# Final layer-3 output group split into two token pairs, across the tensor, vector and store streams

A Trainium2 kernel in raw Bass, reviewed for correctness before it was run.

## The reference

~~~python
import numpy as np
import jax
import jax.numpy as jnp
def _softmax(x, axis=-1):
    return jax.nn.softmax(x, axis=axis)
def _gelu(x):
    return jax.nn.gelu(x, approximate=True)
def _silu(x):
    return jax.nn.silu(x)
def _sigmoid(x):
    return jax.nn.sigmoid(x)
def _layernorm(x, axis=-1, eps=1e-05):
    m = jnp.mean(x, axis=axis, keepdims=True)
    v = jnp.var(x, axis=axis, keepdims=True)
    return (x - m) / jnp.sqrt(v + eps)
def _scatter_add(tgt, idx, src, axis=0):
    return tgt.at[idx].add(src)
def _segment_sum(src, seg, n):
    return jax.ops.segment_sum(src, seg, n)
kernel_name = 'mk_cond_resid_d4_seqx_r8_2746ee'
def setup_inputs(seed: int=0):
    np.random.seed(seed)
    _w = jnp.asarray
    def _rec_inputs():
        import jax
        import jax.numpy as jnp
        _rk = jax.random.key(seed)
        x = 7.22e-05 + 1 * jax.random.normal(jax.random.fold_in(_rk, 1), (8, 128, 512), jnp.float32)
        _lenS = 128 - jax.random.randint(jax.random.fold_in(_rk, 7), (8,), 0, max(1, 128 // 4) + 1, jnp.int32)
        _lenS2 = 128 - jax.random.randint(jax.random.fold_in(_rk, 8), (8,), 0, max(1, 128 // 4) + 1, jnp.int32)
        itok_B_2_6 = jax.random.randint(jax.random.fold_in(_rk, 11), (8,), 2, 7, jnp.int32)
        itok_B_3_7 = jax.random.randint(jax.random.fold_in(_rk, 12), (8,), 3, 8, jnp.int32)
        itok_B_0_2 = jax.random.randint(jax.random.fold_in(_rk, 13), (8,), 0, 3, jnp.int32)
        itok_B_6_15 = jax.random.randint(jax.random.fold_in(_rk, 14), (8,), 6, 16, jnp.int32)
        return (x, itok_B_2_6, itok_B_3_7, itok_B_0_2, itok_B_6_15)
    x, itok_B_2_6, itok_B_3_7, itok_B_0_2, itok_B_6_15 = _rec_inputs()
    def _L0_cond_setup():
        import jax, jax.numpy as jnp
        import numpy as np
        B, N, H, F = (4, 64, 512, 1376)
        L, R, RANK = (1, 16, 16)
        SCALE = 0.5
        key = jax.random.key(seed)
        ks = jax.random.split(key, 12)
        nrm = lambda k, shape, fan: jax.random.normal(k, shape, jnp.float32) * fan ** (-0.5)
        inp = {'x': jax.random.normal(ks[0], (B, N, H), jnp.float32), 'W_gate': nrm(ks[1], (F, H), H), 'W_up': nrm(ks[2], (F, H), H), 'W_down': nrm(ks[3], (H, F), F), 'A_gate': nrm(ks[4], (L, R, RANK, H), H), 'B_gate': nrm(ks[5], (L, R, F, RANK), RANK), 'A_up': nrm(ks[6], (L, R, RANK, H), H), 'B_up': nrm(ks[7], (L, R, F, RANK), RANK), 'A_down': nrm(ks[8], (L, R, RANK, F), F), 'B_down': nrm(ks[9], (L, R, H, RANK), RANK), 'lora_indices': jax.random.randint(ks[10], (B,), 0, R), 'layer_idx': 0}
        return inp
    _L0_cond_all = _L0_cond_setup()
    _L0_cond_in = {k: v for k, v in _L0_cond_all.items() if k in ('W_gate', 'W_up', 'W_down', 'A_gate', 'B_gate', 'A_up', 'B_up', 'A_down', 'B_down')}
    del _L0_cond_all
    def _L1_cond_setup():
        import jax, jax.numpy as jnp
        import numpy as np
        RANK = 16
        ALPHA = 16.0
        SCALING = ALPHA / RANK
        N_ADAPTERS = 8
        IN_F = 512
        OUT_F = 512
        BATCH = 4
        SEQ = 256
        key = jax.random.key(seed)
        kx, ka, kb, ki = jax.random.split(key, 4)
        x = jax.random.normal(kx, (BATCH, SEQ, IN_F), dtype=jnp.float32)
        A = jax.random.normal(ka, (N_ADAPTERS, OUT_F, RANK), dtype=jnp.float32) * 0.02
        B = jax.random.normal(kb, (N_ADAPTERS, RANK, IN_F), dtype=jnp.float32) * 0.02
        adapter_ids = jax.random.randint(ki, (BATCH,), 0, N_ADAPTERS, dtype=jnp.int32)
        return {'x': x, 'A': A, 'B': B, 'adapter_ids': adapter_ids}
    _L1_cond_all = _L1_cond_setup()
    _L1_cond_in = {k: v for k, v in _L1_cond_all.items() if k in ('A', 'B')}
    del _L1_cond_all
    def _L2_cond_setup():
        import jax, jax.numpy as jnp
        import numpy as np
        B, S, D_IN, D_OUT = (4, 256, 512, 512)
        R, NUM_LABELERS = (32, 5)
        LORA_SCALING = 16 / 32
        key = jax.random.key(seed)
        k1, k2, k3, k4, k5 = jax.random.split(key, 5)
        x = jax.random.normal(k1, (B, S, D_IN), dtype=jnp.float32)
        labeler_index = jax.random.randint(k2, (B,), 0, NUM_LABELERS, dtype=jnp.int64)
        W = jax.random.normal(k3, (D_OUT, D_IN), dtype=jnp.float32) * 0.02
        lora_A = jax.random.normal(k4, (NUM_LABELERS, D_IN, R), dtype=jnp.float32) * 0.02
        lora_B_w = jax.random.normal(k5, (D_OUT, R), dtype=jnp.float32) * 0.02
        return {'x': x, 'labeler_index': labeler_index, 'W': W, 'lora_A': lora_A, 'lora_B_w': lora_B_w}
    _L2_cond_all = _L2_cond_setup()
    _L2_cond_in = {k: v for k, v in _L2_cond_all.items() if k in ('W', 'lora_A', 'lora_B_w')}
    del _L2_cond_all
    def _L3_cond_setup():
        import jax, jax.numpy as jnp
        import numpy as np
        B, S, D_IN, D_OUT = (4, 256, 512, 512)
        RANK, MAX_LORAS = (16, 32)
        key = jax.random.key(seed)
        ks = jax.random.split(key, 6)
        x = jax.random.normal(ks[0], (B, S, D_IN), dtype=jnp.float32)
        adapter_ids = jax.random.randint(ks[1], (B,), 0, MAX_LORAS)
        base_weight = jax.random.normal(ks[2], (D_OUT, D_IN), dtype=jnp.float32) * D_IN ** (-0.5)
        base_bias = jax.random.normal(ks[3], (D_OUT,), dtype=jnp.float32) * 0.01
        lora_A_w = jax.random.normal(ks[4], (MAX_LORAS, RANK, D_IN), dtype=jnp.float32) * D_IN ** (-0.5)
        lora_B_w = jax.random.normal(ks[5], (MAX_LORAS, D_OUT, RANK), dtype=jnp.float32) * RANK ** (-0.5)
        return {'x': x, 'adapter_ids': adapter_ids, 'base_weight': base_weight, 'base_bias': base_bias, 'lora_A_w': lora_A_w, 'lora_B_w': lora_B_w}
    _L3_cond_all = _L3_cond_setup()
    _L3_cond_in = {k: v for k, v in _L3_cond_all.items() if k in ('base_weight', 'base_bias', 'lora_A_w', 'lora_B_w')}
    del _L3_cond_all
    return {'x': x, 'itok_B_2_6': itok_B_2_6, 'itok_B_3_7': itok_B_3_7, 'itok_B_0_2': itok_B_0_2, 'itok_B_6_15': itok_B_6_15, 'L0_cond_W_gate': _L0_cond_in['W_gate'], 'L0_cond_W_up': _L0_cond_in['W_up'], 'L0_cond_W_down': _L0_cond_in['W_down'], 'L0_cond_A_gate': _L0_cond_in['A_gate'], 'L0_cond_B_gate': _L0_cond_in['B_gate'], 'L0_cond_A_up': _L0_cond_in['A_up'], 'L0_cond_B_up': _L0_cond_in['B_up'], 'L0_cond_A_down': _L0_cond_in['A_down'], 'L0_cond_B_down': _L0_cond_in['B_down'], 'L1_cond_A': _L1_cond_in['A'], 'L1_cond_B': _L1_cond_in['B'], 'L2_cond_W': _L2_cond_in['W'], 'L2_cond_lora_A': _L2_cond_in['lora_A'], 'L2_cond_lora_B_w': _L2_cond_in['lora_B_w'], 'L3_cond_base_weight': _L3_cond_in['base_weight'], 'L3_cond_base_bias': _L3_cond_in['base_bias'], 'L3_cond_lora_A_w': _L3_cond_in['lora_A_w'], 'L3_cond_lora_B_w': _L3_cond_in['lora_B_w']}
def reference(x, itok_B_2_6, itok_B_3_7, itok_B_0_2, itok_B_6_15, L0_cond_W_gate, L0_cond_W_up, L0_cond_W_down, L0_cond_A_gate, L0_cond_B_gate, L0_cond_A_up, L0_cond_B_up, L0_cond_A_down, L0_cond_B_down, L1_cond_A, L1_cond_B, L2_cond_W, L2_cond_lora_A, L2_cond_lora_B_w, L3_cond_base_weight, L3_cond_base_bias, L3_cond_lora_A_w, L3_cond_lora_B_w):
    import jax
    import jax.numpy as jnp
    def _L0_cond_ref(x, W_gate, W_up, W_down, A_gate, B_gate, A_up, B_up, A_down, B_down, lora_indices, layer_idx):
        import jax, jax.numpy as jnp
        import numpy as np
        B, N, H, F = (4, 64, 512, 1376)
        L, R, RANK = (1, 16, 16)
        SCALE = 0.5
        def lora_add(base, inp, A, B):
            Ab = A[layer_idx][lora_indices]
            Bb = B[layer_idx][lora_indices]
            t = jnp.einsum('bri,bni->bnr', Ab, inp)
            return base + jnp.einsum('bor,bnr->bno', Bb, t) * SCALE
        gate = lora_add(jnp.einsum('bnh,fh->bnf', x, W_gate), x, A_gate, B_gate)
        up = lora_add(jnp.einsum('bnh,fh->bnf', x, W_up), x, A_up, B_up)
        act = jax.nn.silu(gate) * up
        down = lora_add(jnp.einsum('bnf,hf->bnh', act, W_down), act, A_down, B_down)
        return down
    def _L1_cond_ref(x, A, B, adapter_ids):
        import jax, jax.numpy as jnp
        import numpy as np
        RANK = 16
        ALPHA = 16.0
        SCALING = ALPHA / RANK
        N_ADAPTERS = 8
        IN_F = 512
        OUT_F = 512
        BATCH = 4
        SEQ = 256
        B_sel = B[adapter_ids]
        A_sel = A[adapter_ids]
        Bx = jnp.einsum('bni,bri->bnr', x, B_sel)
        out = jnp.einsum('bnr,bor->bno', Bx, A_sel)
        return out * SCALING
    def _L2_cond_ref(x, labeler_index, W, lora_A, lora_B_w):
        import jax, jax.numpy as jnp
        import numpy as np
        B, S, D_IN, D_OUT = (4, 256, 512, 512)
        R, NUM_LABELERS = (32, 5)
        LORA_SCALING = 16 / 32
        base = jnp.einsum('bsi,oi->bso', x, W)
        labelers_A = lora_A[labeler_index]
        low = jnp.einsum('bsi,bir->bsr', x, labelers_A)
        delta = jnp.einsum('bsr,or->bso', low, lora_B_w) * LORA_SCALING
        return base + delta
    def _L3_cond_ref(x, adapter_ids, base_weight, base_bias, lora_A_w, lora_B_w):
        import jax, jax.numpy as jnp
        import numpy as np
        B, S, D_IN, D_OUT = (4, 256, 512, 512)
        RANK, MAX_LORAS = (16, 32)
        result = jnp.einsum('bsd,od->bso', x, base_weight) + base_bias
        A = lora_A_w[adapter_ids]
        Bw = lora_B_w[adapter_ids]
        h = jnp.einsum('bsd,brd->bsr', x, A)
        lora_out = jnp.einsum('bsr,bor->bso', h, Bw)
        result = result + lora_out
        return result.astype(x.dtype)
    x = x + _L0_cond_ref(x, L0_cond_W_gate, L0_cond_W_up, L0_cond_W_down, L0_cond_A_gate, L0_cond_B_gate, L0_cond_A_up, L0_cond_B_up, L0_cond_A_down, L0_cond_B_down, itok_B_2_6, 0)
    x = x + _L1_cond_ref(x, L1_cond_A, L1_cond_B, itok_B_3_7)
    x = x + _L2_cond_ref(x, itok_B_0_2, L2_cond_W, L2_cond_lora_A, L2_cond_lora_B_w)
    x = x + _L3_cond_ref(x, itok_B_6_15, L3_cond_base_weight, L3_cond_base_bias, L3_cond_lora_A_w, L3_cond_lora_B_w)
    return x
_drawn_inputs = setup_inputs
def setup_inputs(seed=0):
    import zlib
    import numpy as np
    out = dict(_drawn_inputs(seed))
    spreads = {}
    factors = {'L2_cond_lora_A': 2.713, 'L2_cond_lora_B_w': 2.72, 'L3_cond_base_bias': 8.0}
    for name, (base, spread) in spreads.items():
        noise = np.random.default_rng([zlib.crc32(name.encode()), seed]).standard_normal(out[name].shape)
        drawn = base * np.exp(spread * noise) if base else spread * noise
        out[name] = jnp.asarray(drawn.astype(out[name].dtype))
    for name, factor in factors.items():
        out[name] = (out[name] * factor).astype(out[name].dtype)
    return out
~~~

## The kernel before

This version passed the check below.

Parts that the change does not touch are left out, as marked.

~~~python
from contextlib import ExitStack
import concourse.bass as bass
from concourse import mybir
F32 = mybir.dt.float32
F32R = mybir.dt.float32r
ALU = mybir.AluOpType
ACT = mybir.ActivationFunctionType
DVE_ENGINE = mybir.EngineType.DVE
ACT_ENGINE = mybir.EngineType.Activation
PE_ENGINE = mybir.EngineType.PE
SP_ENGINE = mybir.EngineType.SP
POOL_ENGINE = mybir.EngineType.Pool
P = 128
BATCH, SEQ, HID, FFN = 8, 128, 512, 1376
TOK = BATCH * SEQ
KT = HID // P
FT = -(-FFN // P)
FPAD = FT * P
HALF = TOK // 2
PAIRS = BATCH // 2
PT = 2 * SEQ
RANK = 16
COPIES = 4
DOWN_TILES = KT * FT
PER_CHUNK = 8
CHUNK = PER_CHUNK * P
DOWN_CHUNKS = -(-DOWN_TILES // PER_CHUNK)
CHUNKS = FT + DOWN_CHUNKS
B_BLOCKS = FT + KT // 2
L0_SCALE, L2_SCALE = 0.5, 0.5
ADAPTERS = {"l0": 16, "l1": 8, "l2": 5, "l3": 32}
def lora_chain_kernel(nc, x_t, weights, indices, gu_a, up_b, down_a, l1_b, l1_a, l2_w, l2_a, l2_b,
                      l3_w, l3_a, l3_b, bias, row_signs, out):
    ctx = ExitStack()
    with ctx:
        def sb(name, shape, dt=F32):
            return ctx.enter_context(nc.sbuf_tensor(name, shape, dt))
        def sem(name):
            return ctx.enter_context(nc.semaphore(name))
# ... lines 40 to 86 left out
        banks = ctx.enter_context(nc.psum_tensor("banks", [P, 8, 512], F32))
# ... lines 88 to 129 left out
        LATE = {"l1_b": 1, "l1_a": 2, "l2_w": 3, "l2_a": 4, "l2_b": 5, "l3_w": 5 + KT,
                "l3_a": 5 + 2 * KT, "l3_b": 5 + 2 * KT + PAIRS}
        LOW_GATE_UP = range(1, 1 + PAIRS)
        LOW_DOWN = PAIRS + 1
        LOW_L1, LOW_L2, LOW_L3 = [[PAIRS + 2 + n for n in both] for both in ((0, 2), (1, 3), (4, 5))]
        DOWN, L1, L2, L3 = range(4)
        ORDER = [(DOWN, ht, h) for ht in range(KT - 1) for h in range(2)] + [(DOWN, KT - 1, 0)] + \
            [(L1, ht, 0) for ht in range(KT)] + [(DOWN, KT - 1, 1)] + [(L1, ht, 1) for ht in range(KT)] + \
            [(layer, ht, h) for layer in (L2, L3) for h in range(2) for ht in range(KT)]
        BANKS = [0, 1, 2, 3, 4, 0, 1] + [3, 4, 0, 1] + [2] + [4, 0, 1, 2] + [7, 3, 4, 0, 1, 2, 7, 3] + \
            [4, 0, 1, 2, 7, 3, 4, 0]
        PLACE = {g: n for n, g in enumerate(ORDER)}
        GU_A_BY_POOL = 4
        PIECES_BEFORE_A = 7
        LOW_BANK, L2_LOW_BANK = 5, 6
        def count(layer, ht, h):
            return PLACE[(layer, ht, h)] + 1
        def bank(layer, ht, h):
            return banks[:, BANKS[PLACE[(layer, ht, h)]], :]
        def bank_free(layer, ht, h):
            n = PLACE[(layer, ht, h)]
            return max([m + 1 for m in range(n) if BANKS[m] == BANKS[n]], default=0)
        def half_of(h):
            return slice(h * HALF, (h + 1) * HALF)
        def pair_of(pair):
            return slice(pair * PT, (pair + 1) * PT)
        def cols_view(cols):
            v = cols.rearrange("p (b r g) -> p b r g", r=RANK, g=COPIES)
            return v[:, :, :, 0:3], v[:, :, :, 3]
        def gate_up_values(pair):
            return (banks[:, 4 + pair, :].rearrange("p (w t) -> p w t", w=2),
                    t_rows[:, 2 * pair * PT:(2 * pair + 2) * PT].rearrange("p (w t) -> p w t", w=2))
        def l2_t(quarter, h, blk):
            return t_rows[32 * quarter:32 * quarter + 32, half_of(h)].rearrange(
                "p (a t) -> p a t", t=PT)[:, :, blk * SEQ:(blk + 1) * SEQ]
        def l2_low(row, blk):
            return banks[row:row + 32, L2_LOW_BANK, :].rearrange(
                "p (a t) -> p a t", t=PT)[:, :, blk * SEQ:(blk + 1) * SEQ]
        block = ctx.enter_context(nc.Block())
        def load_adapters(eng, engine_type, layer, name):
            at = layer * BATCH
            return nc.values_load_multi_w_load_instructions(
                indices[0:1, at:at + BATCH], engines=[engine_type], min_val=0,
                max_val=ADAPTERS[name] - 1)[1]
        def gather_rows(eng, table, adapter, raw, landed):
            for b in range(BATCH):
                src = table(adapter[b])
                rows = slice(64 * (b % 2), 64 * (b % 2) + 64)
                eng.dma_start(raw[rows, b // 2, :], src.unsqueeze(1).broadcast_to(
                    [RANK, COPIES, src.shape[-1]])).then_inc(landed, 16)
        def gather_cols(table, adapter, raw_of, landed, eng, batches=range(BATCH)):
            for b in batches:
                src = table[bass.ds(adapter[b], 1)]
                src = src.rearrange("a p k r -> (a p) k r") if len(src.shape) == 4 else \
                    src.rearrange("a p c -> (a p) c")
                eng.dma_start(raw_of(b), src).then_inc(landed, 16)
        def gu_a_raw_of(b):
            return gu_a_raw[:, b, :, :, :].rearrange("p w k r -> p (w k r)")
        @block.sync
        def _(sp):
            def x_piece(c):
                h, k = divmod(c, KT)
                sp.dma_start(x_res[:, k, half_of(h)], x_t[k, :, half_of(h)]).then_inc(x_piece_landed[c], 16)
            for k in range(KT):
                sp.dma_start(w_raw[:, 0, k * 256:(k + 1) * 256],
                             weights[0, :, k * 256:(k + 1) * 256]).then_inc(w_piece_landed[k], 16)
                x_piece(k)
            for c in range(KT, KT + 4):
                x_piece(c)
            sp.dma_start(w_raw[:, 1, :], weights[1]).then_inc(w_landed[1], 16)
            l0 = load_adapters(sp, SP_ENGINE, 0, "l0")
            def b_block(n):
                return lambda a: up_b[bass.ds(a, 1), n].rearrange("a r c -> (a r) c")
            for n in range(2):
                gather_rows(sp, b_block(n), l0, b_raw_at[n], b_landed[n])
            sp.wait_ge(piece_ready, KT)
            sp.dma_start(w_raw[:, 0, :], weights[2]).then_inc(w_landed[0], 16)
            with nc.Fori(0, (FT - 1) // 2, engines=[SP_ENGINE]) as i:
                for u in range(2):
                    sp.wait_ge(b_ready, 2 * i + (1 + u))
                    gather_rows(sp, lambda a: up_b[bass.ds(a, 1), bass.ds(2 * i + (2 + u), 1)].rearrange(
                        "a n r c -> (a n r) c"), l0, b_raw_at[u], b_landed[u])
                    sp.wait_ge(w_ready, 2 * i + (1 + u))
                    sp.dma_start(w_raw[:, (1 + u) % 2, :], weights[bass.ds(2 * i + (3 + u), 1)].rearrange(
                        "a p c -> (a p) c")).then_inc(w_landed[(1 + u) % 2], 16)
            sp.wait_ge(b_ready, B_BLOCKS - 2)
            gather_rows(sp, b_block(B_BLOCKS - 1), l0, b_raw_at[0], b_landed[0])
            for n in range(FT + 2, CHUNKS):
                sp.wait_ge(w_ready, n - 2)
                sp.dma_start(w_raw[:, n % 2, :], weights[n]).then_inc(w_landed[n % 2], 16)
                if n == FT + 2:
                    sp.wait_ge(act_ready, 2 * FT)
                    sp.wait_ge(b_ready, B_BLOCKS - 1)
                    sp.dma_start(silu_out[:, :], l2_w).then_inc(late_landed["l2_w"], 16)
                    sp.wait_ge(down_a_ready, FT)
                    sp.dma_start(l2_b_raw, l2_b).then_inc(late_landed["l2_b"], 16)
            sp.wait_ge(w_ready, CHUNKS - 1)
            sp.dma_start(w_raw[:, :, :].rearrange("p a b -> p (a b)"), l3_w).then_inc(
                late_landed["l3_w"], 16)
            for h in range(2):
                for ht in range(KT):
                    sp.wait_ge(x_summed, count(L3, ht, h))
                    sp.dma_start(out[ht, :, half_of(h)], x_res[:, ht, half_of(h)]).then_inc(out_stored, 16)
            sp.wait_ge(out_stored, 16 * 2 * KT)
        @block.gpsimd
        def _(pool):
            l0 = load_adapters(pool, POOL_ENGINE, 0, "l0")
            gather_cols(gu_a, l0, gu_a_raw_of, gu_a_landed[0], pool, range(GU_A_BY_POOL))
            pool.dma_start(sign_col[:, :], row_signs).then_inc(signs_landed, 16)
            pool.dma_start(bias_col[:, :], bias).then_inc(bias_landed, 16)
            gather_cols(down_a, l0, lambda b: down_a_raw[:, b, :, :].rearrange(
                "p f r -> p (f r)"), down_a_landed, pool)
            l1 = load_adapters(pool, POOL_ENGINE, 1, "l1")
            pool.wait_ge(gu_a_ready, 1)
            gather_rows(pool, lambda a: l1_a[bass.ds(a, 1)].rearrange("a r o -> (a r) o"), l1, l1_a_raw,
                        late_landed["l1_a"])
            pool.wait_ge(down_a_ready, FT)
            gather_cols(l1_b, l1, lambda b: l1_b_raw[:, b, :, :].rearrange("p k r -> p (k r)"),
                        late_landed["l1_b"], pool)
            l2 = load_adapters(pool, POOL_ENGINE, 2, "l2")
            pool.wait_ge(b_ready, B_BLOCKS)
            gather_cols(l2_a, l2, lambda b: l2_a_raw[:, :, b // 2, 32 * (b % 2):32 * (b % 2) + 32], late_landed["l2_a"], pool)
            l3 = load_adapters(pool, POOL_ENGINE, 3, "l3")
            pool.wait_ge(late_ready, LATE["l1_b"])
            gather_cols(l3_a, l3, lambda b: l3_a_raw[:, b, :, :].rearrange("p k r -> p (k r)"),
                        late_landed["l3_a"], pool)
            pool.wait_ge(late_ready, LATE["l1_a"])
            gather_rows(pool, lambda a: l3_b[bass.ds(a, 1)].rearrange("a r o -> (a r) o"), l3, l3_b_raw,
                        late_landed["l3_b"])
        @block.scalar
        def _(act):
            def hi(dst, src):
                return nc.scalar.activation(dst, src, ACT.Copy)
            def signed(dst, src, sign):
                return nc.scalar.activation(dst, src, ACT.Copy, scale=sign)
            act.wait_ge(scratch_zeroed, 1)
            nc.scalar.activation(scratch[:, :], scratch[:, :], ACT.Silu)
            l0 = load_adapters(act, ACT_ENGINE, 0, "l0")
            for c in range(2 * KT):
# ... lines 269 to 280 left out
                act.wait_ge(x_piece_landed[c], 16)
                hi(x_hl[:, 0, k, half_of(h)], x_res[:, k, half_of(h)]).then_inc(x_piece_hi, 1)
                if c < BATCH - GU_A_BY_POOL:
                    gather_cols(gu_a, l0, gu_a_raw_of, gu_a_landed[1], act, [GU_A_BY_POOL + c])
# ... lines 285 to 289 left out
            def down_a_split(ft, slot):
                his, _ = cols_view(down_a_cols[:, slot, :, :].rearrange("p a c -> p (a c)"))
                hi(his, down_a_raw[:, :, ft, :].unsqueeze(3).broadcast_to(
                    [P, BATCH, RANK, 3])).then_inc(down_a_hi, 1)
            def t_split(row_half, dst, src, sign):
                rows = slice(64 * row_half, 64 * row_half + 64)
                return signed(dst[rows], src[rows], sign[rows])
            def ffn_half(ft, h, step, first):
                act.wait_ge(gate_up_done, step + 1)
                if not first:
                    act.wait_ge(act_ready, step - 1)
                nc.scalar.activation(silu_out[:, half_of(h)], banks[:, 2 * h, :], ACT.Silu).then_inc(
                    silu_done, 1)
            def ffn_hi(ft, h, step):
                act.wait_ge(product_done, step + 1)
                hi(act_hl[:, ft, 0, half_of(h)], silu_out[:, half_of(h)]).then_inc(act_hi, 1)
            def weights_hi(slot, landed):
                act.wait_ge(w_landed[slot], landed)
# ... lines 308 to 324 left out
            with nc.Fori(0, (FT - 1) // 2, engines=[ACT_ENGINE]) as i:
                for u in range(2):
# ... lines 327 to 330 left out
                    for h in range(2):
# ... lines 332 to 346 left out
                        act.wait_ge(product_done, step + 1)
                        hi(act_at(h), silu_out[:, half_of(h)]).then_inc(act_hi, 1)
            weights_hi(0, 16 * (FT + 1) // 2)
            act.wait_ge(low_done, LOW_DOWN)
# ... lines 351 to 361 left out
            def x_hi_part(base, ht, h):
                act.wait_ge(x_summed, count(base, ht, h))
                dst = x3_hl if base == L2 else x_hl
                hi(dst[:, 0, ht, half_of(h)], x_res[:, ht, half_of(h)]).then_inc(x_hi, 1)
            def cols_hi(cols, raw):
                his, _ = cols_view(cols)
                return hi(his, raw.unsqueeze(3).broadcast_to([P, BATCH, RANK, 3]))
            def rows_signed(name, rows, raw, gathers):
                act.wait_ge(late_landed[name], 16 * gathers)
                signed(rows, raw, b_sign).then_inc(late_hi, 1)
            def matrix_hi(name, dst, raw):
                act.wait_ge(late_landed[name], 16)
                hi(dst[:, :, 0, :], raw).then_inc(late_hi, 1)
            def low_signed(event, h):
                act.wait_ge(low_done, event)
# ... lines 377 to 379 left out
                for r in range(2):
                    at = slice(r * SEQ, (r + 1) * SEQ)
                    t_split(r, dst[:, :, at], src[:, :, at], t_sign).then_inc(t_half_signed, 1)
            def l2_low_hi(event, h):
                act.wait_ge(low_done, event)
# ... lines 385 to 425 left out
            for ht in range(KT):
                x_hi_part(L1, ht, 1)
                hi(l3_w_hl[:, ht, 0, :], l3_w_raw[:, ht, :]).then_inc(late_hi, 1)
            act.wait_ge(late_landed["l3_a"], 16 * BATCH)
            act.wait_ge(late_landed["l3_b"], 16 * BATCH)
            for ht in range(KT):
# ... lines 432 to 434 left out
                cols_hi(l3_a_cols[ht], l3_a_raw[:, :, ht, :]).then_inc(late_hi, 1)
            act.wait_ge(group_done, count(L1, KT - 1, 1))
            for ht in range(KT):
                signed(l3_b_rows[:, ht, :], l3_b_raw[:, ht, :], b_sign).then_inc(late_hi, 1)
                if ht == KT - 1:
                    low_signed(LOW_L3[0], 0)
# ... lines 441 to 443 left out
        def _(dve):
            def lo(dst, src, hi_part):
                return nc.vector.tensor_tensor(dst, src, hi_part.bitcast(F32), ALU.subtract)
            def add_signed(rows, raw):
                return nc.vector.tensor_tensor(rows, raw, rows.bitcast(F32), ALU.add)
            nc.vector.memset(scratch[:, :], 0.0).then_inc(scratch_zeroed, 1)
            nc.vector.memset(zeros[:, :].bitcast(F32), 0.0).then_inc(zeros_set, 1)
            nc.vector.memset(t_rows[:, :].bitcast(F32), 0.0).then_inc(t_zeroed, 1)
            def cols_lo(cols, raw):
                his, los = cols_view(cols)
                return lo(los, raw, his[:, :, :, 0])
            for c in range(2 * KT):
                h, k = divmod(c, KT)
                if c == PIECES_BEFORE_A:
                    for n in range(2 * KT):
                        dve.wait_ge(gu_a_hi, n + 1)
                        last = cols_lo(gu_a_cols[:, n // KT, n % KT, :], gu_a_raw[:, :, n // KT, n % KT, :])
                    last.then_inc(gu_a_ready, 1)
                if h == 0:
                    dve.wait_ge(w_piece_hi, c + 1)
                    at = slice(k * 256, (k + 1) * 256)
                    lo(w_hl[:, 0, 1, at], w_raw[:, 0, at], w_hl[:, 0, 0, at])
                dve.wait_ge(x_piece_hi, c + 1)
                lo(x_hl[:, 1, k, half_of(h)], x_res[:, k, half_of(h)], x_hl[:, 0, k, half_of(h)]).then_inc(
                    piece_ready, 1)
            dve.wait_ge(signs_landed, 16)
            nc.vector.tensor_scalar(t_sign_half[:, :], t_sign, L0_SCALE, None, ALU.mult).then_inc(
                sign_scaled, 1)
            def b_block_add(n, slot):
                dve.wait_ge(b_signed, n + 1)
                add_signed(b_rows[:, slot, :, :], b_raw_at[slot]).then_inc(b_ready, 1)
            def t_add(rows, dst, src, scale):
                return nc.vector.scalar_tensor_tensor(out=dst[rows], in0=src[rows], scalar=scale,
                                                      in1=dst[rows].bitcast(F32), op0=ALU.mult,
                                                      op1=ALU.add)
            def weights_lo(slot, count, m=CHUNK):
                dve.wait_ge(w_hi, count)
                lo(w_hl[:, slot, 1, 0:m], w_raw[:, slot, 0:m], w_hl[:, slot, 0, 0:m]).then_inc(w_ready, 1)
            weights_lo(1, 1)
            b_block_add(0, 0)
            for pair in range(PAIRS):
                gu_low, gu_t = gate_up_values(pair)
                for r in range(2):
                    at = slice(r * SEQ, (r + 1) * SEQ)
                    dve.wait_ge(t_half_signed, 2 * pair + r + 1)
                    last = t_add(slice(64 * r, 64 * r + 64), gu_t[:, :, at], gu_low[:, :, at], L0_SCALE)
                last.then_inc(t_ready, 1)
            def product(h, step):
                dve.wait_ge(silu_done, step + 1)
                nc.vector.tensor_tensor(silu_out[:, half_of(h)], banks[:, 2 * h + 1, :],
                                        silu_out[:, half_of(h)], ALU.mult).then_inc(product_done, 1)
            for h in range(2):
                product(h, h)
                if h == 1:
                    b_block_add(1, 1)
                    dve.wait_ge(down_a_hi, 1)
                    cols_lo(down_a_cols[:, 0, :, :].rearrange("p a c -> p (a c)"),
                            down_a_raw[:, :, 0, :]).then_inc(down_a_ready, 1)
                dve.wait_ge(act_hi, h + 1)
                lo(act_hl[:, 0, 1, half_of(h)], silu_out[:, half_of(h)],
                   act_hl[:, 0, 0, half_of(h)]).then_inc(act_ready, 1)
            with nc.Fori(0, (FT - 1) // 2, engines=[DVE_ENGINE]) as i:
                for u in range(2):
                    ft, slot = 2 * i + (1 + u), (1 + u) % 2
                    ft_at = bass.ds(ft, 1)
                    for h in range(2):
                        step = 4 * i + (2 + 2 * u + h)
                        dve.wait_ge(silu_done, step + 1)
                        nc.vector.tensor_tensor(silu_out[:, half_of(h)], banks[:, 2 * h + 1, :],
                                                silu_out[:, half_of(h)], ALU.mult).then_inc(
                                                    product_done, 1)
                        if h == 0:
                            dve.wait_ge(w_hi, ft + 1)
                            lo(w_hl[:, 1 - slot, 1, :], w_raw[:, 1 - slot, :],
                               w_hl[:, 1 - slot, 0, :]).then_inc(w_ready, 1)
                        else:
                            dve.wait_ge(b_signed, ft + 2)
                            add_signed(b_rows[:, 1 - slot, :, :], b_raw_at[1 - slot]).then_inc(b_ready, 1)
                            dve.wait_ge(down_a_hi, ft + 1)
                            cols_lo(down_a_cols[:, slot, :, :].rearrange("p a c -> p (a c)"),
                                    down_a_raw[:, :, ft_at, :].rearrange(
                                        "p b f r -> p b (f r)")).then_inc(down_a_ready, 1)
                        dve.wait_ge(act_hi, step + 1)
                        lo(act_hl[:, ft_at, 1, half_of(h)].rearrange("p a t -> p (a t)"),
                           silu_out[:, half_of(h)],
                           act_hl[:, ft_at, 0, half_of(h)].rearrange("p a t -> p (a t)")).then_inc(
                               act_ready, 1)
            weights_lo(0, FT + 1)
            down_t = t_rows[:, 0:PAIRS * PT].rearrange("p (a t) -> p a t", t=PT)
            for r in range(2):
                at = slice(r * SEQ, (r + 1) * SEQ)
                dve.wait_ge(t_half_signed, 2 * (LOW_DOWN - 1) + r + 1)
                last = t_add(slice(64 * r, 64 * r + 64), down_t[:, :, at], banks[:, 4:8, at], L0_SCALE)
            last.then_inc(t_ready, 1)
            def down_chunk_lo(c):
                weights_lo((FT + c) % 2, FT + c, min(PER_CHUNK, DOWN_TILES - c * PER_CHUNK) * P)
            def x_sum(base, ht, h):
                dve.wait_ge(group_done, count(base, ht, h))
                nc.vector.tensor_tensor(x_res[:, ht, half_of(h)], bank(base, ht, h),
                                        x_res[:, ht, half_of(h)], ALU.add).then_inc(x_summed, 1)
            def x_lo_part(base, ht, h):
                dve.wait_ge(x_hi, count(base, ht, h))
                dst = x3_hl if base == L2 else x_hl
                lo(dst[:, 1, ht, half_of(h)], x_res[:, ht, half_of(h)],
                   dst[:, 0, ht, half_of(h)]).then_inc(x_ready, 1)
            def late(name):
                dve.wait_ge(late_hi, LATE[name])
            def x_groups(base, which):
                for i, (ht, h) in enumerate(which):
# ... lines 553 to 578 left out
            lo(l2_a_cols[:, :, :, 64:128], l2_a_raw, l2_a_cols[:, :, :, 0:64]).then_inc(late_ready, 1)
            def low_add(event, h):
                dst = t_rows[:, PAIRS * PT + h * HALF:PAIRS * PT + (h + 1) * HALF].rearrange(
                    "p (a t) -> p a t", t=PT)
                src = banks[:, LOW_BANK, :].rearrange("p (a t) -> p a t", t=PT)
                for r in range(2):
                    at = slice(r * SEQ, (r + 1) * SEQ)
                    dve.wait_ge(t_half_signed, 2 * (event - 1) + r + 1)
                    last = t_add(slice(64 * r, 64 * r + 64), dst[:, :, at], src[:, :, at], 1.0)
                last.then_inc(t_ready, 1)
            def l2_low_lo(event, h):
                dve.wait_ge(t_half_signed, 2 * event)
                for blk in range(2):
                    last = nc.vector.scalar_tensor_tensor(
                        out=l2_t(2, h, blk), in0=l2_low(32 * blk, blk), scalar=L2_SCALE,
                        in1=l2_t(blk, h, blk).bitcast(F32), op0=ALU.mult, op1=ALU.subtract)
                last.then_inc(t_ready, 1)
            low_add(LOW_L1[0], 0)
            late("l2_b")
            add_signed(l2_b_rows, l2_b_raw).then_inc(late_ready, 1)
            x_groups(L1, [(ht, 0) for ht in range(KT)])
            x_groups(DOWN, [(3, 1)])
            l2_low_lo(LOW_L2[0], 0)
            low_add(LOW_L1[1], 1)
            x_groups(L1, [(ht, 1) for ht in range(KT)])
            for ht in range(KT):
                x_sum(L2, ht, 0)
                dve.wait_ge(late_hi, LATE["l2_b"] + 1 + ht)
                lo(l3_w_hl[:, ht, 1, :], l3_w_raw[:, ht, :], l3_w_hl[:, ht, 0, :]).then_inc(late_ready, 1)
                x_lo_part(L2, ht, 0)
                if ht == 1:
                    l2_low_lo(LOW_L2[1], 1)
            for k in range(KT):
                dve.wait_ge(late_hi, LATE["l3_w"] + 1 + k)
                cols_lo(l3_a_cols[k], l3_a_raw[:, :, k, :]).then_inc(late_ready, 1)
            for ht in range(KT):
                x_sum(L2, ht, 1)
                dve.wait_ge(late_hi, LATE["l3_a"] + 1 + ht)
                add_signed(l3_b_rows[:, ht, :], l3_b_raw[:, ht, :]).then_inc(late_ready, 1)
                if ht == KT - 1:
                    low_add(LOW_L3[0], 0)
                x_lo_part(L2, ht, 1)
            dve.wait_ge(bias_landed, 16)
            for h in range(2):
                for ht in range(KT):
                    if (ht, h) == (2, 0):
                        low_add(LOW_L3[1], 1)
                    dve.wait_ge(group_done, count(L3, ht, h))
                    nc.vector.scalar_tensor_tensor(
                        out=x_res[:, ht, half_of(h)], in0=bank(L3, ht, h),
                        scalar=bias_col[:, ht:ht + 1], in1=x_res[:, ht, half_of(h)],
                        op0=ALU.add, op1=ALU.add).then_inc(x_summed, 1)
        @block.tensor
        def _(pe):
            def passes(dst, w_hi_tile, w_lo_tile, m_hi, m_lo, start, stop=False):
                nc.tensor.matmul(dst, w_hi_tile, m_hi, start=start, stop=False)
                nc.tensor.matmul(dst, w_hi_tile, m_lo, start=False, stop=False)
                return nc.tensor.matmul(dst, w_lo_tile, m_hi, start=False, stop=stop)
            def x_tile(k, h, s, x=x_hl):
                return x[:, s, k, half_of(h)]
            def gate_up_k(slot, k, h):
                for w in range(2):
                    at = slice((2 * k + w) * P, (2 * k + w + 1) * P)
                    passes(banks[:, 2 * h + w, :], w_hl[:, slot, 0, at], w_hl[:, slot, 1, at],
                           x_tile(k, h, 0), x_tile(k, h, 1), k == 0, k == KT - 1)
            def gate_up_low(slot, h):
                for w in range(2):
                    for pair in range(2 * h, 2 * h + 2):
                        c0 = (pair % 2) * PT
                        last = nc.tensor.matmul(banks[:, 2 * h + w, c0:c0 + PT],
                                                b_rows[:, slot, pair, w * P:(w + 1) * P],
                                                t_rows[:, (2 * pair + w) * PT:(2 * pair + w + 1) * PT],
                                                start=False, stop=True, skip_group_check=True)
                last.then_inc(gate_up_done, 1)
            def down_low(act_of, slot):
                for pair in range(PAIRS):
                    for s in range(2):
                        last = nc.tensor.matmul(banks[:, 4 + pair, 0:PT], down_a_cols[:, slot, pair, :],
                                                act_of(s, pair), start=False, stop=True,
                                                skip_group_check=True)
                return last
            def gu_low_cols(h):
                for pair in range(2 * h, 2 * h + 2):
                    for w in range(2):
                        for k in range(KT):
# ... lines 664 to 679 left out
            gu_low_cols(1)
            pe.wait_ge(t_ready, LOW_GATE_UP[PAIRS // 2 - 1])
            pe.wait_ge(b_ready, 1)
            gate_up_low(0, 0)
# ... lines 684 to 706 left out
            def down_tile(t, halves, freed=None):
# ... lines 708 to 713 left out
                for h in halves:
                    if k == 0 and ht < 2:
                        pe.wait_ge(product_done, 2 * FT - 1 + ht)
                    elif k == 0 and bank_free(DOWN, ht, h):
                        pe.wait_ge(x_summed, bank_free(DOWN, ht, h))
                    last = passes(bank(DOWN, ht, h), w_hl[:, slot, 0, cols], w_hl[:, slot, 1, cols],
                                  act_hl[:, k, 0, half_of(h)], act_hl[:, k, 1, half_of(h)], k == 0,
# ... lines 721 to 723 left out
            def low_rows(base, ht, h, rows_of, t_base):
                for pair in range(2 * h, 2 * h + 2):
                    c0 = (pair % 2) * PT
                    last = nc.tensor.matmul(bank(base, ht, h)[:, c0:c0 + PT], rows_of(pair),
                                            t_rows[:, t_base + pair * PT:t_base + (pair + 1) * PT],
                                            start=(base == L1 and pair % 2 == 0), stop=True,
                                            skip_group_check=True)
                last.then_inc(group_done, 1)
            def down_rows(ht, h):
                low_rows(DOWN, ht, h, lambda pair: b_rows[
                    :, (FT + ht // 2) % 2, pair, (ht % 2) * P:(ht % 2 + 1) * P], 0)
            for ht in range(KT - 1):
# ... lines 736 to 748 left out
                for h in range(2):
                    down_rows(ht, h)
            def low_cols(cols, h, x):
                for pair in range(2 * h, 2 * h + 2):
                    c0 = (pair % 2) * PT
# ... lines 754 to 761 left out
            def l1_groups(h):
                pe.wait_ge(t_ready, LOW_L1[h])
                for ht in range(KT):
                    pe.wait_ge(x_summed, bank_free(L1, ht, h))
                    low_rows(L1, ht, h, lambda pair: l1_a_rows[:, pair, ht * P:(ht + 1) * P], PAIRS * PT)
            for k in range(FT):
                down_tile((KT - 1) * FT + k, [0], act_tile_used)
            down_rows(KT - 1, 0)
            for k in range(FT):
                if k == 4:
                    pe.wait_ge(late_ready, LATE["l1_b"])
                    pe.wait_ge(x_ready, count(DOWN, KT - 1, 0))
                    low_cols(l1_b_cols, 0, x_hl)
                if k == 7:
# ... lines 776 to 779 left out
            def main(base, ht, h, w, x, tiles=range(KT)):
                cols = slice(ht * P, (ht + 1) * P)
                if tiles[0] == 0 and bank_free(base, ht, h):
                    pe.wait_ge(x_summed, bank_free(base, ht, h))
                for k in tiles:
                    passes(bank(base, ht, h), w[:, k, 0, cols], w[:, k, 1, cols],
                           x_tile(k, h, 0, x), x_tile(k, h, 1, x), k == 0, k == KT - 1)
            def l2_low_cols(h, tiles=range(KT)):
                for k in tiles:
                    pe.wait_ge(x_ready, count(L1, k, h))
                    for pair in range(2 * h, 2 * h + 2):
                        for s in range(2):
# ... lines 792 to 800 left out
            def l2_rows(ht, h):
                pe.wait_ge(t_ready, LOW_L2[h])
                nc.tensor.matmul(bank(L2, ht, h), l2_b_rows[:, ht * P:(ht + 1) * P],
                                 t_rows[:, half_of(h)], start=False, stop=True,
                                 skip_group_check=True).then_inc(group_done, 1)
            def l3_group(ht, h):
                main(L3, ht, h, l3_w_hl, x3_hl)
                pe.wait_ge(late_ready, LATE["l3_b"])
                pe.wait_ge(t_ready, LOW_L3[h])
                low_rows(L3, ht, h, lambda pair: l3_b_rows[:, pair, ht * P:(ht + 1) * P], PAIRS * PT)
            pe.wait_ge(late_ready, LATE["l2_a"])
            for k in range(KT):
                l2_low_cols(0, [k])
                l2_main(0, 0, [k])
                if k == 0:
                    l2_main(1, 0, [k])
            pe.wait_ge(x_ready, count(DOWN, KT - 1, 1))
            low_cols(l1_b_cols, 1, x_hl)
            l2_main(1, 0, range(1, KT))
            l1_groups(1)
            pe.wait_ge(late_ready, LATE["l2_b"])
            l2_rows(0, 0)
            l2_rows(1, 0)
            l2_main(2, 0)
            l2_rows(2, 0)
            l2_main(3, 0)
            l2_low_cols(1)
            l2_rows(3, 0)
            l2_main(0, 1)
            l2_main(1, 1)
            l2_rows(0, 1)
            l2_rows(1, 1)
            l2_main(2, 1)
            l2_rows(2, 1)
            l2_main(KT - 1, 1)
            l2_rows(KT - 1, 1)
            pe.wait_ge(late_ready, LATE["l3_a"])
            pe.wait_ge(x_ready, count(L2, KT - 1, 0))
            low_cols(l3_a_cols, 0, x3_hl)
            for ht in range(KT):
                l3_group(ht, 0)
                if ht == 1:
                    pe.wait_ge(x_ready, count(L2, KT - 1, 1))
                    low_cols(l3_a_cols, 1, x3_hl)
            for ht in range(KT):
                l3_group(ht, 1)
def kernel(**inputs):
    import numpy as np
    import concourse.bacc as bacc
    from concourse.bass_utils import run_bass_kernel_spmd
    a = {k: np.asarray(v) for k, v in inputs.items()}
    def pad_f(m, axis):
        widths = [(0, 0)] * m.ndim
        widths[axis] = (0, FPAD - FFN)
        return np.pad(m, widths)
    def cols_table(t):
        n, r, f = t.shape
        return t.reshape(n, r, f // P, P).transpose(0, 3, 2, 1)
    def gate_up_tiles(w):
        return pad_f(w, 0).reshape(FT, P, KT, P).transpose(0, 3, 2, 1)
    gu = np.stack([gate_up_tiles(a["L0_cond_W_gate"]), gate_up_tiles(a["L0_cond_W_up"])], 3)
    gu = gu.reshape(FT, P, CHUNK)
    down = pad_f(a["L0_cond_W_down"], 1).reshape(KT, P, FT, P).transpose(0, 2, 3, 1)
    down = np.pad(down.reshape(DOWN_TILES, P, P),
                  [(0, DOWN_CHUNKS * PER_CHUNK - DOWN_TILES), (0, 0), (0, 0)])
    down = down.reshape(DOWN_CHUNKS, PER_CHUNK, P, P).transpose(0, 2, 1, 3).reshape(DOWN_CHUNKS, P, CHUNK)
    def rows_ffn(t):
        return pad_f(t[0], 1).reshape(-1, FT, P, RANK).transpose(0, 1, 3, 2)
    up_b = np.stack([rows_ffn(a["L0_cond_B_gate"]), rows_ffn(a["L0_cond_B_up"])], 3)
    up_b = up_b.reshape(-1, FT, RANK, 2 * P)
    down_b = a["L0_cond_B_down"][0].reshape(-1, KT // 2, 2 * P, RANK).transpose(0, 1, 3, 2)
    def square(w):
        return w.T.reshape(KT, P, HID).transpose(1, 0, 2).reshape(P, KT * HID)
    sign = np.zeros((P, 3), np.float32)
    sign[2::4, 0] = -1.0
    sign[1::4, 1] = -1.0
    sign[P // 4:P // 2, 2] = -1.0
    data = {
        "x_t": a["x"].reshape(TOK, HID).T.reshape(KT, P, TOK),
        "weights": np.concatenate([gu, down], 0),
# ... lines 881 to 890 left out
        "l2_b": np.tile(a["L2_cond_lora_B_w"].T, (COPIES, 1)),
# ... lines 892 to 899 left out
    for name, v in data.items():
        arrays[name] = np.ascontiguousarray(v)
        args.append(nc.dram_tensor(name, v.shape, mybir.dt.from_np(v.dtype), kind="ExternalInput").ap())
    out_t = nc.dram_tensor("out_t", (KT, P, TOK), F32, kind="ExternalOutput").ap()
# ... lines 904 to 908 left out
~~~

## The change

The last group of the layer-3 projection, row tile `KT - 1` of the second token half, is computed as two 256-column pieces with one `group_done` increment each. The vector engine can then add bias and residual to the first piece, and the sync engine can store it, while the tensor engine is still working on the second. A shared list `OUT_PARTS` gives both consumers the same nine parts in the same order, which shortens the serial tail of the kernel.

~~~diff
--- before.py
+++ after.py
@@ -164,8 +164,11 @@
                 "p (a t) -> p a t", t=PT)[:, :, blk * SEQ:(blk + 1) * SEQ]
         def l2_low(row, blk):
             return banks[row:row + 32, L2_LOW_BANK, :].rearrange(
                 "p (a t) -> p a t", t=PT)[:, :, blk * SEQ:(blk + 1) * SEQ]
+        OUT_PARTS = [(ht, half_of(h)) for h in range(2) for ht in range(KT)][:-1] + \
+            [(KT - 1, pair_of(pair)) for pair in (PAIRS - 2, PAIRS - 1)]
+        FIRST_OUT = count(L3, 0, 0)
         block = ctx.enter_context(nc.Block())
         def load_adapters(eng, engine_type, layer, name):
             at = layer * BATCH
             return nc.values_load_multi_w_load_instructions(
@@ -225,13 +228,12 @@
                     sp.dma_start(l2_b_raw, l2_b).then_inc(late_landed["l2_b"], 16)
             sp.wait_ge(w_ready, CHUNKS - 1)
             sp.dma_start(w_raw[:, :, :].rearrange("p a b -> p (a b)"), l3_w).then_inc(
                 late_landed["l3_w"], 16)
-            for h in range(2):
-                for ht in range(KT):
-                    sp.wait_ge(x_summed, count(L3, ht, h))
-                    sp.dma_start(out[ht, :, half_of(h)], x_res[:, ht, half_of(h)]).then_inc(out_stored, 16)
-            sp.wait_ge(out_stored, 16 * 2 * KT)
+            for n, (ht, tokens) in enumerate(OUT_PARTS):
+                sp.wait_ge(x_summed, FIRST_OUT + n)
+                sp.dma_start(out[ht, :, tokens], x_res[:, ht, tokens]).then_inc(out_stored, 16)
+            sp.wait_ge(out_stored, 16 * len(OUT_PARTS))
         @block.gpsimd
         def _(pool):
             l0 = load_adapters(pool, POOL_ENGINE, 0, "l0")
             gather_cols(gu_a, l0, gu_a_raw_of, gu_a_landed[0], pool, range(GU_A_BY_POOL))
@@ -618,17 +620,17 @@
                 if ht == KT - 1:
                     low_add(LOW_L3[0], 0)
                 x_lo_part(L2, ht, 1)
             dve.wait_ge(bias_landed, 16)
-            for h in range(2):
-                for ht in range(KT):
-                    if (ht, h) == (2, 0):
-                        low_add(LOW_L3[1], 1)
-                    dve.wait_ge(group_done, count(L3, ht, h))
-                    nc.vector.scalar_tensor_tensor(
-                        out=x_res[:, ht, half_of(h)], in0=bank(L3, ht, h),
-                        scalar=bias_col[:, ht:ht + 1], in1=x_res[:, ht, half_of(h)],
-                        op0=ALU.add, op1=ALU.add).then_inc(x_summed, 1)
+            for n, (ht, tokens) in enumerate(OUT_PARTS):
+                h, c0 = divmod(tokens.start, HALF)
+                if (ht, h) == (2, 0):
+                    low_add(LOW_L3[1], 1)
+                dve.wait_ge(group_done, FIRST_OUT + n)
+                nc.vector.scalar_tensor_tensor(
+                    out=x_res[:, ht, tokens], in0=bank(L3, ht, h)[:, c0:c0 + tokens.stop - tokens.start],
+                    scalar=bias_col[:, ht:ht + 1], in1=x_res[:, ht, tokens],
+                    op0=ALU.add, op1=ALU.add).then_inc(x_summed, 1)
         @block.tensor
         def _(pe):
             def passes(dst, w_hi_tile, w_lo_tile, m_hi, m_lo, start, stop=False):
                 nc.tensor.matmul(dst, w_hi_tile, m_hi, start=start, stop=False)
@@ -841,10 +843,20 @@
                 l3_group(ht, 0)
                 if ht == 1:
                     pe.wait_ge(x_ready, count(L2, KT - 1, 1))
                     low_cols(l3_a_cols, 1, x3_hl)
-            for ht in range(KT):
+            for ht in range(KT - 1):
                 l3_group(ht, 1)
+            last_bank = bank(L3, KT - 1, 1)
+            cols = slice((KT - 1) * P, KT * P)
+            for pair in (PAIRS - 2, PAIRS - 1):
+                dst = last_bank[:, (pair % 2) * PT:(pair % 2 + 1) * PT]
+                for k in range(KT):
+                    passes(dst, l3_w_hl[:, k, 0, cols], l3_w_hl[:, k, 1, cols],
+                           x3_hl[:, 0, k, pair_of(pair)], x3_hl[:, 1, k, pair_of(pair)], k == 0)
+                nc.tensor.matmul(dst, l3_b_rows[:, pair, cols],
+                                 t_rows[:, (PAIRS + pair) * PT:(PAIRS + pair + 1) * PT],
+                                 start=False, stop=True).then_inc(group_done, 1)
 def kernel(**inputs):
     import numpy as np
     import concourse.bacc as bacc
     from concourse.bass_utils import run_bass_kernel_spmd
~~~

## The check

The check is the build for the chip, then a run in the instruction-level simulator with its race detector on. The run must end, and the outputs must be finite and agree with the reference within bounds. The ways it can end:

A. it passes
B. a data race: two accesses to the same memory (SBUF, PSUM or DRAM) that nothing orders, a PSUM bank conflict among them
C. a semaphore race: a wait that different increments can meet, or an increment or clear that is not ordered with a wait and can change what the wait sees
D. deadlock or hang: instructions wait on each other for ever, whether the build finds the cycle, the simulator stops, or the run times out
E. NaN or inf turns up in an output or on the way
F. wrong values: finite, but they differ from the reference by more than the check allows
G. a read of memory that was never written or still holds another tile's data, or an access out of bounds
H. the build refuses the kernel: no space, an operand or instruction that the hardware rules do not allow, or a check of the builder such as low-precision accumulation
I. the chip stops the program with an error

## The review, before the run

**Counts.** `ORDER` has 24 groups before layer 3, so `FIRST_OUT = count(L3, 0, 0)` is 25. `OUT_PARTS` holds seven full halves and two pairs, nine parts in all.
- The tensor engine raises `group_done` to 31 with seven `l3_group` calls, then to 32 and 33 with the two new closing matmuls.
- The vector engine waits for 25 to 33 and raises `x_summed` to 33.
- The sync engine waits for 25 to 33, issues nine stores and waits for 144. All of these match, and no wait lacks its increment.

**Indices.** `pair_of(2)` is 512:768 and `pair_of(3)` is 768:1024. `divmod(tokens.start, HALF)` gives (1, 0) and (1, 256), so `in0` is columns 0:256 and then 256:512 of the bank. On the tensor side `dst` uses the same two ranges. The `t_rows` offset `(PAIRS + pair) * PT` equals the old `PAIRS * PT + pair * PT`. `cols` and the weight slices are those that `main` used. `(ht, h) == (2, 0)` still holds exactly once, so `low_add(LOW_L3[1], 1)` runs once.

**The dropped bank wait.** `main` waited for `x_summed` to reach `bank_free`; the new block does not. Group (L3, 3, 1) is place 31, bank 0, last used by place 25, (L3, 1, 0), so 26 is needed. The explicit waits before it reach only 25, through place 30 on bank 4. However, `l3_group(0, 1)` waits for `t_ready` of 11. The vector engine raises that in `low_add(LOW_L3[1], 1)`, which stands after its sum of (1, 0). The in-order vector queue therefore closes this.

**Accumulation bits.** Each piece opens with `k == 0` as `start`. The second start clears the written-bits of the whole bank, including columns 0:256. The first piece already has its last matmul by then, and its data are not cleared. Each group opens and stops on one region, so the group check has no evident complaint. The sums are finite and correct if the accesses do not collide.

**Other reads.** `x3_hl` for the second half was awaited before `low_cols(l3_a_cols, 1, x3_hl)`. `l3_b_rows` and `t_rows` were awaited by earlier groups. The stores read `x_res` columns that no later vector instruction writes.

**Bank 0 during the tail.** This is the place to trust least. Both pieces lie in `last_bank = bank(L3, KT - 1, 1)`, which is bank 0, on all 128 partitions. After the first piece's `.then_inc(group_done, 1)` the tensor engine goes straight on to `pair = 3` and issues twelve passes and one low-rank matmul into columns 256:512. The same increment releases the vector engine's `dve.wait_ge(group_done, FIRST_OUT + n)` at 32. That engine then reads columns 0:256 of the same bank.

No semaphore orders that read against the thirteen writes. The tensor engine waits on nothing between the pairs. The vector read of 256 elements is much shorter than the thirteen matmuls, so the two overlap in time as well.

The bytes are disjoint, but that does not help. The Trainium skill, page "PSUM — Partial Sum Buffer", says that two engines on one bank and 32-partition quadrant collide even at disjoint columns. It reports wrong read data and a hardware error for a matmul write against a vector read.

The rest of the kernel avoids this. Gate and up use separate banks, layer groups signal only after the whole bank is written, and the low-rank splits other than layer 2's put the scalar and vector engines on different 64-row halves. The old last group also raised `group_done` only once, after both pairs. The new split is by columns, so all four quadrants are shared.

Putting the second pair in a bank already released, or holding its matmuls until the first part is summed, would remove the conflict. The remaining uncertainty is whether the race detector works by bank or only by bytes.

Chances: A 20%, B 70%, C 2%, D 1%, E 1%, F 2%, G 1%, H 2%, I 1%.

Forecast: B

## The result

The version failed with a data race.

~~~text
PsumBankConflict: PSUM bank conflict (core 0): DVE READ(banks) and the earlier PE WRITE(banks) both use PSUM bank 0, partitions 0-31, and nothing orders them: the earlier instruction is PE instruction #1410 and engine DVE is only synchronized with PE instructions through #1397. Two engines may not access one 2048-byte PSUM bank within the same 32-partition quadrant at the same time, reads included and whether or not their bytes overlap (here partitions 0-127 on PE and 0-127 on DVE): the bank is one single-ported RAM per partition and the hardware does not arbitrate. On trn2 the NEFF runs to completion and NRT reports TRAINIUM_NC_ERROR_TYPE_PSUM_COLLISION (NRT_EXEC_COMPLETED_WITH_ERR, code 1004), a colliding read can return corrupted data and a colliding Activation or DVE write is mostly dropped; measured for every pairing of a PE write, an Activation read or write and a DVE read or write in one block, clean across quadrants and across banks. Order the two with a semaphore wait, or put them on different banks. (neuron-cc's scheduler fences such pairs, in a pass concourse does not run; Tile serializes the accesses to each PSUM bank.)
Prior Instruction I-2829 :  PE Matmult out=[dt.float32@banks_set+256:[[4096, 128], [1, 256]]] in=[dt.float32r@t_rows_set+1792:[[2048, 128], [1, 256]], dt.float32r@act_hl_set+5504:[[22528, 128], [1, 128]]] start_tensor_calc=False stop_tensor_calc=True tile_size=(128, 128) tile_position=(0, 0)  update:S[group_done]++1
Current Instruction I-1701 : DVE TensorScalarPtr wait:S[group_done]>=32 out=[dt.float32@x_res_set+3584:[[4096, 128], [1, 256]]] in=[dt.float32@banks_set:[[4096, 128], [1, 256]], dt.float32@bias_col_set+3:[[4, 128], [1, 1]], dt.float32@x_res_set+3584:[[4096, 128], [1, 256]]] op0=AluOpType.add reverse0=False op1=AluOpType.add reverse1=False apply_transpose=False is_tensor_scalar_addr=False is_scalar_tensor_tensor=True is_tensor_tensor_scan=False negate_second_output=False  update:S[x_summed]++1
~~~

## The repair

A later version passed the same check. Against the failing version:

~~~diff
--- before.py
+++ after.py
@@ -162,18 +162,21 @@
         def l2_t(quarter, h, blk):
             return t_rows[32 * quarter:32 * quarter + 32, half_of(h)].rearrange(
                 "p (a t) -> p a t", t=PT)[:, :, blk * SEQ:(blk + 1) * SEQ]
         def l2_low(row, blk):
             return banks[row:row + 32, L2_LOW_BANK, :].rearrange(
                 "p (a t) -> p a t", t=PT)[:, :, blk * SEQ:(blk + 1) * SEQ]
         OUT_PARTS = [(ht, half_of(h)) for h in range(2) for ht in range(KT)][:-1] + \
             [(KT - 1, pair_of(pair)) for pair in (PAIRS - 2, PAIRS - 1)]
         FIRST_OUT = count(L3, 0, 0)
+        def out_bank(ht, tokens):
+            return banks[:, L2_LOW_BANK, :] if (ht, tokens) == OUT_PARTS[-1] else \
+                bank(L3, ht, tokens.start // HALF)
         block = ctx.enter_context(nc.Block())
         def load_adapters(eng, engine_type, layer, name):
             at = layer * BATCH
             return nc.values_load_multi_w_load_instructions(
                 indices[0:1, at:at + BATCH], engines=[engine_type], min_val=0,
                 max_val=ADAPTERS[name] - 1)[1]
         def gather_rows(eng, table, adapter, raw, landed):
             for b in range(BATCH):
                 src = table(adapter[b])
@@ -616,24 +619,24 @@
             for ht in range(KT):
                 x_sum(L2, ht, 1)
                 dve.wait_ge(late_hi, LATE["l3_a"] + 1 + ht)
                 add_signed(l3_b_rows[:, ht, :], l3_b_raw[:, ht, :]).then_inc(late_ready, 1)
                 if ht == KT - 1:
                     low_add(LOW_L3[0], 0)
                 x_lo_part(L2, ht, 1)
             dve.wait_ge(bias_landed, 16)
             for n, (ht, tokens) in enumerate(OUT_PARTS):
-                h, c0 = divmod(tokens.start, HALF)
+                h = tokens.start // HALF
                 if (ht, h) == (2, 0):
                     low_add(LOW_L3[1], 1)
                 dve.wait_ge(group_done, FIRST_OUT + n)
                 nc.vector.scalar_tensor_tensor(
-                    out=x_res[:, ht, tokens], in0=bank(L3, ht, h)[:, c0:c0 + tokens.stop - tokens.start],
+                    out=x_res[:, ht, tokens], in0=out_bank(ht, tokens)[:, 0:tokens.stop - tokens.start],
                     scalar=bias_col[:, ht:ht + 1], in1=x_res[:, ht, tokens],
                     op0=ALU.add, op1=ALU.add).then_inc(x_summed, 1)
         @block.tensor
         def _(pe):
             def passes(dst, w_hi_tile, w_lo_tile, m_hi, m_lo, start, stop=False):
                 nc.tensor.matmul(dst, w_hi_tile, m_hi, start=start, stop=False)
                 nc.tensor.matmul(dst, w_hi_tile, m_lo, start=False, stop=False)
                 return nc.tensor.matmul(dst, w_lo_tile, m_hi, start=False, stop=stop)
             def x_tile(k, h, s, x=x_hl):
@@ -840,22 +843,22 @@
             pe.wait_ge(x_ready, count(L2, KT - 1, 0))
             low_cols(l3_a_cols, 0, x3_hl)
             for ht in range(KT):
                 l3_group(ht, 0)
                 if ht == 1:
                     pe.wait_ge(x_ready, count(L2, KT - 1, 1))
                     low_cols(l3_a_cols, 1, x3_hl)
             for ht in range(KT - 1):
                 l3_group(ht, 1)
-            last_bank = bank(L3, KT - 1, 1)
             cols = slice((KT - 1) * P, KT * P)
+            pe.wait_ge(x_summed, bank_free(L3, KT - 1, 1))
             for pair in (PAIRS - 2, PAIRS - 1):
-                dst = last_bank[:, (pair % 2) * PT:(pair % 2 + 1) * PT]
+                dst = out_bank(KT - 1, pair_of(pair))[:, 0:PT]
                 for k in range(KT):
                     passes(dst, l3_w_hl[:, k, 0, cols], l3_w_hl[:, k, 1, cols],
                            x3_hl[:, 0, k, pair_of(pair)], x3_hl[:, 1, k, pair_of(pair)], k == 0)
                 nc.tensor.matmul(dst, l3_b_rows[:, pair, cols],
                                  t_rows[:, (PAIRS + pair) * PT:(PAIRS + pair + 1) * PT],
                                  start=False, stop=True).then_inc(group_done, 1)
 def kernel(**inputs):
     import numpy as np
     import concourse.bacc as bacc
~~~

## Which parts matter

Each of these was run through the same check:

- only the part of the repair at lines 171 to 171 (from `block = ctx.enter_context(nc.Block())`) of the failing version: failed with a data race, as before
- the repair without its part at lines 625 to 625 (from `h, c0 = divmod(tokens.start, HALF)`) of the failing version: passed the check
- the repair without its part at lines 849 to 852 (from `last_bank = bank(L3, KT - 1, 1)`) of the failing version: failed with a data race, as before

## Why

**The fault.** The failing version computes the last group in two pieces inside one bank: `last_bank = bank(L3, KT - 1, 1)` and `dst = last_bank[:, (pair % 2) * PT:(pair % 2 + 1) * PT]`. Group (L3, 3, 1) is place 31 of `ORDER`, and `BANKS[31]` is 0. The first piece fills columns 0:256 of bank 0 and the second fills columns 256:512, both on all 128 partitions.

**The order of events.**
- Each piece takes `KT` = 4 calls of `passes`, which is 12 matmuls, and one closing low-rank matmul, so 13 in all.
- The first closing matmul raises `group_done` to 32. The tensor engine then starts the second piece without a wait.
- The same increment releases the vector sum that waits for 32. It reads `banks_set` at offset 0, 256 columns, and writes `x_res_set+3584`, which is 3 * 1024 + 512: row tile 3, pair 2.

The message carries the same numbers. The vector engine is synchronized through PE instruction #1397, and the unordered write is #1410. The difference is 13, one piece. #1410 writes `banks_set+256` and raises `group_done` itself, so it is the closing matmul of the second piece and #1397 that of the first. The bytes are disjoint, but bank and quadrants are the same, and the vector engine's next wait, for 33, stands only after this read.

**What removes it.** `out_bank` sends the last part to `banks[:, L2_LOW_BANK, :]`, bank 6, and leaves the other parts where they were. On the tensor side `dst = out_bank(KT - 1, pair_of(pair))[:, 0:PT]` writes the second piece there. On the vector side `in0=out_bank(ht, tokens)[:, 0:tokens.stop - tokens.start]` reads it from there. Nothing writes bank 0 after the first piece any more, so the read at 32 meets no later write. This is a cure: the two accesses now use different banks, and the overlap is kept.

By the code, bank 6 is free by then. It does not occur in `BANKS`. Its last vector reads, in `l2_low_lo(LOW_L2[1], 1)`, raise the `t_ready` value that `l2_rows(ht, 1)` waits for. Those reads first wait for `t_half_signed`. Part of the scalar engine's side is left out, but the whole repair passed.

**What the runs decide.**
- Adding only the helper at line 171 failed as before: a definition that nobody calls moves no access.
- Leaving out the change at line 625 passed. `h, c0 = divmod(tokens.start, HALF)` gives the same `h`, and `c0` is simply unused, so that part is tidying.
- Leaving out the part at lines 849 to 852 failed as before. The tensor engine then still writes both pieces into bank 0.

The repair without its vector line `in0=out_bank(ht, tokens)[:, 0:tokens.stop - tokens.start]` was not run. By the code, with the old `in0` and the old `divmod` line that sets `c0`, the last sum would then read columns 256:512 of bank 0, where the second piece no longer lands.

**What stays open.** Lines 849 to 852 carry both the new `dst` and the new `pe.wait_ge(x_summed, bank_free(L3, KT - 1, 1))`. No run separates them. The wait asks for 26, the release of bank 0 by place 25. It cannot cure the reported conflict, because it stands before both pieces and the conflict lies between them. It restores a wait that `main` had. Before it, the ordering came from `pe.wait_ge(t_ready, LOW_L3[h])`, since `low_add(LOW_L3[1], 1)` follows the sum of place 25 in the vector stream. Whether the check passes without that wait is not run.

## On a chip

It would very likely do harm on a chip. The Trainium skill, page "PSUM — Partial Sum Buffer", reports that a tensor-engine write and a vector read on one bank and quadrant raise a collision error even at disjoint columns, end the run with status 1004 and mostly return wrong data to the reader. By the code, the read is released just as the tensor engine goes on writing that bank, so the two would very likely meet.

## The review in hindsight

The review forecast B and named the vector read and the thirteen writes that nothing orders against it, the last of which is the write in the message. The deciding step was to follow the tensor engine past the first increment: after `.then_inc(group_done, 1)` it "goes straight on to `pair = 3`", thirteen matmuls into the bank that the wait at 32 lets the vector engine read. It then judged by bank and quadrant rather than by bytes. The message confirms this with 1410 − 1397 = 13 and with its words "whether or not their bytes overlap".

One step is loose. The review says the vector read "is much shorter than the thirteen matmuls, so the two overlap in time as well". A shorter read does not by itself overlap. What makes overlap likely is that the read is released at the moment when the second piece begins. The report in any case rests on missing order, not on time.

Its doubt about a detector that works by bytes is answered by the message. Of its two remedies, moving the second pair to a released bank is what the repair does. Holding back its matmuls until the first part is summed was not run.

## What to carry to other kernels

When a PSUM result is split so that a consumer can start on the first piece early, check which bank the producer writes next. Disjoint columns are not enough: by the skill's PSUM page and the run above, two engines on one bank and quadrant need an order between them. Count the producer's instructions after the increment that releases the reader, and either put the next piece in another free bank or make the producer wait. When the bank moves, move both the write and the read, and check that the new bank's last users are done.
